# A change to a kernel

A Trainium2 kernel in raw Bass. Each change is traced through the code before it is run; then its result is given, and at the end why.

## The inputs

From the reference program:

~~~python
kernel_name = 'mk_xattn_ffn_d1_seqx_r8_17efa5'
~~~

The reference program's inputs, by name, type and shape:

~~~text
x: float32 [32, 64, 512]
ctx_4096: float32 [32, 64, 512]
L0_xattn_Wq: float32 [64, 64]
L0_xattn_bq: float32 [64]
L0_xattn_Wk: float32 [64, 64]
L0_xattn_bk: float32 [64]
L0_xattn_Wv: float32 [64, 64]
L0_xattn_bv: float32 [64]
L0_xattn_Wo: float32 [64, 64]
L0_xattn_bo: float32 [64]
L0_ffn_qweight: int32 [64, 512]
L0_ffn_qzeros: int32 [4, 64]
L0_ffn_scales: float16 [4, 512]
L0_ffn_g_idx: int32 [512]
L0_ffn_bias: float16 [512]
~~~

## The kernel

This version passes the check below. Parts that the changes do not touch are left out, as marked.

~~~python
from contextlib import ExitStack
import concourse.bass as bass
from concourse import mybir
F32 = mybir.dt.float32
BF16 = mybir.dt.bfloat16
F16 = mybir.dt.float16
I32 = mybir.dt.int32
ALU = mybir.AluOpType
ACT = mybir.ActivationFunctionType
AX = mybir.AxisListType
P = 128
B, C, T = 32, 64, 512
H, WIN = 8, 16
HD = C // H
HH = H // 2
PAIRS = 2
NB = 2 * PAIRS
STEPS = B // NB
QB = 16
KB = 32
NU = T // QB
LEFT = WIN // 2
TP = (NU - 1) * QB + KB
OCT = 8
NQ = NU // 4
NO = NU // OCT
CELLS = OCT * NB
SLOTS = 8
GROUPS, IN_F, OUT_F = 4, 512, 512
NIB = 8
KC = IN_F // P
EPS = 1e-5
MASKED = 1e30
SUM_LAG, NORM_LAG = 2, 3
TURN_LAG, REST_LAG, VALUE_LAG, TAKE_LAG = 4, 5, 6, 7
S_BANKS = 2
FILLED = (2, 6)
ENDING = 5
WARM = 2
LAST_ON_BANK = {0: 6, 1: 7}
LAST_PARTS = (slice(0, 6 * 64), slice(6 * 64, T))
class Step:
    def __init__(self, i, k):
        self.i, self.k = i, k
        self.par = k % 2
    def after(self, per, event=0):
        return self.i * (2 * per) + (self.k * per + event + 1)
    def before(self, per):
        return self.i * (2 * per) + self.k * per
    def shift(self, d):
        return Step(self.i, self.k + d)
def run_steps(eng, step, ending):
    step(Step(0, 0), False, False, True, True)
    step(Step(0, 1), False, True, True, True)
    for k in range(2, STEPS - 1):
        step(Step(0, k), True, True, True, True)
    step(Step(0, STEPS - 1), True, True, True, False, range(ENDING))
    ending(Step(0, STEPS - 1), Step(0, STEPS - 2))
def lagged(s, lag, cur, done, at):
    if s >= lag:
        return [(at, s - lag)] if cur else []
    return [(at.shift(-1), s - lag + SLOTS)] if done else []
def lagged_octet(s, lag, cur, done, at):
    return [(st, k // 2) for st, k in lagged(s, lag, cur, done, at) if k % 2 == 0]
def build(nc, x, ctx_in, wq, bq, wk, bk, wv, bv, wo, bo, qweight, qzeros, scales, g_idx, bias, out):
# ... lines 66 to 68 left out
    with ExitStack() as es:
        def sb(name, shape, dt=F32):
            return es.enter_context(nc.sbuf_tensor(name, shape, dt))
        def ps(name):
            return es.enter_context(nc.psum_tensor(name, [P, 512], F32))
        def sem(name):
            return es.enter_context(nc.semaphore(name))
# ... lines 76 to 79 left out
        rstd, shift, rstd2, shift2 = (sb(name, [P, PAIRS]) for name in ("rstd", "shift", "rstd2", "shift2"))
# ... lines 81 to 89 left out
        v_diag = sb("v_diag", [P, 2, NU, H, NB, HD], F16)
# ... lines 91 to 118 left out
        batch_of_row = sb("batch_of_row", [P, NB])
# ... lines 120 to 126 left out
        def carve(n, dt):
            taken[0] += 2 * n
            return scratch[:, taken[0] - 2 * n:taken[0]].bitcast(dt)
        part_i, part_f = carve(4, I32), carve(4, F32)
        col_i, col_f = carve(P, I32), carve(P, F32)
        ahead, before, beyond = carve(KB, F32), carve(KB, F32), carve(KB, F32)
# ... lines 133 to 136 left out
        s_pair = es.enter_context(nc.psum_tensor("ps_s", [P, 2, 512], F32))
        t_pair = es.enter_context(nc.psum_tensor("ps_t", [P, 2, 512], F32))
        ps_s = [s_pair[:, i, :] for i in range(S_BANKS)]
        ps_t = [t_pair[:, i, :] for i in range(2)]
        ps_o = es.enter_context(nc.psum_tensor("ps_o", [P, 2, 512], F32))
# ... lines 142 to 181 left out
        k_rest = sem("k_rest")
        q_zeroed = [sem(f"q_zeroed{i}") for i in range(2)]
        q_spread = [sem(f"q_spread{i}") for i in range(2)]
        k_zeroed = sem("k_zeroed")
        k_spread = sem("k_spread")
        vt_ready = sem("vt_ready")
        v_rest = sem("v_rest")
        v_diag_ready = sem("v_diag_ready")
        v_diag_first = sem("v_diag_first")
        scored = sem("scored")
        maxed = sem("maxed")
        shifted = sem("shifted")
        exped = sem("exped")
        halved = sem("halved")
        summed = sem("summed")
        inverted = sem("inverted")
        normed = sem("normed")
        turned = sem("turned")
        windowed = sem("windowed")
        p_main = sem("p_main")
        p_rest = sem("p_rest")
        valued = sem("valued")
        att_ready = sem("att_ready")
        wo_done = sem("wo_done")
# ... lines 206 to 219 left out
        N_FFN_LOADS = 3
        N_BIAS_LOADS = 4
        N_LATE_LOADS = 2
        SPREAD = 16 * H
        K_SPREAD = 16 * 2 * PAIRS
        def x_row(at, view):
            if isinstance(at.i, int):
                return view[2 * at.i + at.k]
            return view[bass.ds(at.i * 2 + at.k, 1), :, :, :].rearrange("n p q t -> (n p) q t")
        def bank_of_probs(k):
            return probs[:, k // 2, 4 * (k % 2):4 * (k % 2) + 4, :, :].rearrange("p u b w -> p (u b w)")
        def q_bank(at, pr):
            return ps_o[:, 0, :] if at.k == 0 and pr == 1 else ps_m[0][:, :]
        def k_bank(at, pr):
            return ps_o[:, 1, :] if at.k == 0 and pr == 1 else ps_m[1][:, :]
        def bias_halves(eng, tile, vector):
            for b in range(2):
                eng.dma_start(tile[b * C:(b + 1) * C, :], vector.rearrange("(h c) -> c h", c=HD).unsqueeze(2),
                              allow_slow_non_contiguous=True).then_inc(biases_in, 16)
# ... lines 239 to 248 left out
        def zeros_of_q(half):
            return q_diag[:, 2 * half:2 * half + 2, :, :, :].rearrange("p f u h t -> p (f u h t)").bitcast(F32)
        def zeros_of_k(par):
            return k_diag[par][:, :, :, :, :].rearrange("p q b a t -> p (q b a t)").bitcast(F32)
        def is_last(at):
            return at.k == STEPS - 1
        def turn_bank(at, q):
            return (ps_s if is_last(at) and q >= 6 else ps_t)[q % 2]
        def value_banks(at, o):
            return t_pair if is_last(at) and o == NO - 1 else ps_o
        def pt_of(at, q):
            if is_last(at) and q >= 6:
                return xn[:, q % 2, :].bitcast(F16).rearrange("p (a u c) -> p a u c", a=2, c=P)
            return pt[:, q % 2, :, :, :]
        def out_bank(at, pr):
            return (ps_s if is_last(at) else ps_m)[pr]
        def part_bank(pr, part):
            return (ps_s[pr], ps_o[:, pr, :])[part]
        def x1_of(at, pr):
            return (x_sb if is_last(at) else x1s[at.par])[:, pr, :]
        def x2_of(at, pr):
            return v_parts[1 - at.par][:, pr, 0:2 * T].bitcast(F32) if is_last(at) else x2[:, pr, :]
        def x2t_of(at, pr):
            return c_sb[:, pr, :].bitcast(F16) if is_last(at) else x2t[:, pr, :]
        def ff_of(at, pr):
            return k32[:, pr * T // 2:(pr + 1) * T // 2].bitcast(F16) if is_last(at) else ff16[:, pr, :]
        def of_head(at, o, h):
            rows = slice(h * NB * HD, (h + 1) * NB * HD)
            return (att[at.par][rows, 2 * o:2 * o + 2, :, :].rearrange("p q f (u t) -> p (q f u) t", t=QB),
                    value_banks(at, o)[rows, :, :].rearrange("p q (a h t) -> p (q a) h t", h=HH, t=QB)[:, :, h, :])
        block = es.enter_context(nc.Block())
        @block.sync
        def _(sp):
            def load_x(at):
                if at.k > 0:
                    sp.wait_ge(xn_ready, at.before(2))
                sp.dma_start(x_sb[:, :, :], x_row(at, x_v)).then_inc(x_in, 16)
            def load_c(at):
                if at.k > 0:
                    sp.wait_ge(k_done, at.before(2))
                    sp.wait_ge(v_done, at.before(2))
                sp.dma_start(c_sb[:, :, :], x_row(at, ctx_v)).then_inc(c_in, 16)
            def load_residual(at):
                if at.k > 0:
                    sp.wait_ge(x1_ready, at.before(2))
                sp.dma_start(xr_sb[:, :, :], x_row(at, x_v)).then_inc(xr_in, 16)
            def store(at, pr):
                sp.wait_ge(out_ready, at.after(2, pr))
                sp.dma_start(x_row(at, out_v)[:, pr, :], x1_of(at, pr)).then_inc(stored[pr], 16)
            def spread_q(at, half):
                sp.wait_ge(q_rest, at.after(2, 1))
                if at.k == 0:
                    sp.wait_ge(q_zeroed[half], 1)
                else:
                    sp.wait_ge(scored, at.shift(-1).after(8, 4 * half + 3))
                quarters_of_q(range(2 * half, 2 * half + 2), q_spread[half])
            def quarters_of_q(some, signal):
                rows = slice(some[0], some[-1] + 1)
                for h in range(H):
                    sp.dma_start(q_diag[h:P:H, rows, :, h, :].rearrange("p f u t -> p (f u) t"),
                                 q_parts[h:P:H, rows, :, :, :].rearrange("p f q a (u t) -> p (f q a u) t", t=QB)
                                 ).then_inc(signal, 16)
            def step(at, done2, done, cur, nxt):
                more = at.k + 2 < STEPS
                for s in range(SLOTS):
# ... lines 314 to 328 left out
            def twice(w):
                return w.unsqueeze(0).broadcast_to([2, C, w.shape[1]])
# ... lines 331 to 364 left out
        def _(pool):
# ... lines 366 to 372 left out
            def root(at, mv, var_done, rs, sh, rs_done):
                pool.wait_ge(var_done, at.after(4, 3))
                pool.tensor_tensor(rs[:, :], mv[:, :, 1], minus_half[:, :], ALU.pow).then_inc(rs_done, 1)
                pool.wait_ge(rs_done, at.after(2, 0))
                pool.tensor_tensor(sh[:, :], mv[:, :, 0], rs[:, :], ALU.mult).then_inc(rs_done, 1)
            def rest_of_q(at, pr):
                pool.wait_ge(q_out, at.after(2, pr))
                pool.tensor_tensor(q_parts[:, :, pr, 1, :], q32[:, :].rearrange("p (f t) -> p f t", f=4),
                                   q_parts[:, :, pr, 0, :], ALU.subtract).then_inc(q_rest, 1)
            def rest_of_k(at, pr):
                pool.wait_ge(k_out, at.after(2, pr))
                pool.tensor_tensor(k_parts[:, 1, pr, :], k32[:, :], k_parts[:, 0, pr, :],
                                   ALU.subtract).then_inc(k_rest, 1)
            def outputs(at, pr):
                if at.k == 0 and pr == 0:
                    pool.wait_ge(late_in, 16 * N_LATE_LOADS)
                pool.wait_ge(ff_out, at.after(2, pr))
                pool.tensor_tensor(ff_of(at, pr), ff_of(at, pr), bias_sb[:, :], ALU.add).then_inc(ff_biased, 1)
                pool.wait_ge(ff_biased, at.after(2, pr))
                pool.tensor_tensor(x1_of(at, pr), x1_of(at, pr), ff_of(at, pr), ALU.add).then_inc(out_ready, 1)
            def half_sums(at, o):
                pool.wait_ge(exped, at.after(8, 2 * o + 1))
                if at.k > 0 or o > 0:
                    pool.wait_ge(summed, at.before(NO) + o)
                src = probs[:, o, :, :, :].rearrange("p u b w -> p (u b) w")
                pool.tensor_tensor(half_sum[:, :, :], src[:, :, 0:KB // 2], src[:, :, KB // 2:KB],
                                   ALU.add).then_inc(halved, 1)
            def normalise(at, o):
                pool.wait_ge(inverted, at.after(NO, o))
                src = probs[:, o, :, :, :].rearrange("p u b w -> p (u b) w")
                pool.tensor_tensor(src, src, inv_sum[:, o % 2, :].unsqueeze(2).broadcast_to([P, CELLS, KB]),
                                   ALU.mult).then_inc(normed, 1)
            def step(at, done2, done, cur, nxt, slots=range(SLOTS)):
                for s in slots:
                    if cur and not done and s == 2:
                        root(at.shift(1), mean_var, x_var, rstd, shift, x_rstd)
                    for st, o in lagged_octet(s, SUM_LAG, cur, done, at):
                        half_sums(st, o)
                    if cur and s == 6 and at.k + 2 < STEPS:
                        root(at.shift(2), mean_var, x_var, rstd, shift, x_rstd)
                    for st, o in lagged_octet(s, NORM_LAG, cur, done, at):
                        normalise(st, o)
                    if done2 and nxt and s == 2:
                        outputs(at.shift(-2), 0)
                    if done2 and nxt and s == 6:
                        outputs(at.shift(-2), 1)
                    if done and s == 7:
                        root(at.shift(-1), mean_var2, x1_var, rstd2, shift2, x1_rstd)
                    if nxt and s in (3, 4):
                        rest_of_q(at.shift(1), s - 3)
                    if nxt and s in (4, 5):
                        rest_of_k(at.shift(1), s - 4)
            def root_of_last(pr):
                pool.wait_ge(last_var, 3 * (pr + 1))
                one = slice(pr, pr + 1)
                pool.tensor_tensor(rstd2[:, one], mean_var2[:, pr, 1:2], minus_half[:, one], ALU.pow).then_inc(last_rstd, 1)
                pool.wait_ge(last_rstd, 2 * pr + 1)
                pool.tensor_tensor(shift2[:, one], mean_var2[:, pr, 0:1], rstd2[:, one], ALU.mult).then_inc(last_rstd, 1)
            def ending(last, prev):
                normalise(last, 1)
                half_sums(last, 2)
                normalise(last, 2)
                half_sums(last, 3)
                normalise(last, 3)
                root(prev, mean_var2, x1_var, rstd2, shift2, x1_rstd)
                pool.wait_ge(x2_ready, prev.after(2, 1))
                root_of_last(0)
                root_of_last(1)
# ... lines 441 to 446 left out
        def _(act):
            def normed_rows(pr, src, dst, rs, sh, ready):
                act.activation(dst, src, ACT.Identity, scale=rs[:, pr:pr + 1],
                               bias=sh[:, pr:pr + 1]).then_inc(ready, 1)
            def norm_x(at):
                act.wait_ge(x_rstd, at.after(2, 1))
                act.wait_ge(q_done, at.before(2))
                for pr in range(PAIRS):
                    normed_rows(pr, x_sb[:, pr, :], xn[:, pr, :], rstd, shift, xn_ready)
            def norm_x1(at, pr):
                if is_last(at):
                    act.wait_ge(last_rstd, 2 * (pr + 1))
                    act.wait_ge(v_diag_ready, at.shift(-1).after(2, 1))
                else:
                    act.wait_ge(x1_rstd, at.after(2, 1))
                    if at.k > 0:
                        act.wait_ge(ft_done, at.shift(-1).after(2, pr))
                normed_rows(pr, x1_of(at, pr), x2_of(at, pr), rstd2, shift2, x2_ready)
            def lay_out(tile, n, rows, b):
                return act.activation(tile[rows, b * C:(b + 1) * C], w_rows[rows, n, :], ACT.Copy)
            act.wait_ge(half_ready, 1)
            act.activation(gate[:, :], minus_half[:, 0:1], ACT.Copy).then_inc(warmed, 1)
            bias_halves(act, bq_sb, bq)
            bias_halves(act, bk_sb, bk)
# ... lines 471 to 476 left out
            def weight_turned(n, tile):
                act.wait_ge(w_turned, n + 1)
                src, dst = (ps_s + ps_t)[n][:, 0:P], tile[:, :]
                if n < 2:
                    src = src.rearrange("p (b h c) -> p b h c", b=2, c=HD)
                    dst = dst.rearrange("p (b c h) -> p b h c", b=2, c=HD)
                act.activation(dst, src, ACT.Copy).then_inc(wt_copied, 1)
            weight_turned(0, wq_t)
            weight_turned(1, wk_t)
# ... lines 486 to 490 left out
            op.then_inc(laid, 1)
            def q_taken_out(at, pr):
                act.wait_ge(q_done, at.after(2, pr))
                if at.k == 0:
                    act.activation(q_parts[:, :, pr, 0, :], q_bank(at, pr).rearrange("p (f t) -> p f t", f=4),
                                   ACT.Identity, bias=bq_sb[:, 0:1]).then_inc(q_out, 1)
                    return
                act.wait_ge(q_rest, at.before(2) + pr)
                if at.k > 0 and pr == 0:
                    for half in range(2):
                        act.wait_ge(q_spread[half], at.before(SPREAD))
                act.activation(q32[:, :], ps_m[0][:, :], ACT.Identity, bias=bq_sb[:, 0:1])
                act.activation(q_parts[:, :, pr, 0, :], ps_m[0][:, :].rearrange("p (f t) -> p f t", f=4), ACT.Identity,
                               bias=bq_sb[:, 0:1]).then_inc(q_out, 1)
            def k_taken_out(at, pr):
                act.wait_ge(k_done, at.after(2, pr))
                if at.k == 0:
                    act.activation(k_parts[:, 0, pr, :], k_bank(at, pr), ACT.Identity,
                                   bias=bk_sb[:, 0:1]).then_inc(k_out, 1)
                    return
                act.wait_ge(k_rest, at.before(2) + pr)
                act.activation(k32[:, :], ps_m[1][:, :], ACT.Identity, bias=bk_sb[:, 0:1])
                if at.k > 0 and pr == 0:
                    act.wait_ge(k_spread, at.before(K_SPREAD))
                act.activation(k_parts[:, 0, pr, :], ps_m[1][:, :], ACT.Identity,
                               bias=bk_sb[:, 0:1]).then_inc(k_out, 1)
            def v_half_out(at, half):
                act.wait_ge(v_done, at.after(2, half))
                act.wait_ge(vt_ready, at.before(2))
                act.activation(v_pairs[:, 0, LEFT:LEFT + T, half], ps_m[half][:, :], ACT.Identity,
                               bias=bv_sb[:, half:half + 1]).then_inc(v_out, 1)
            def first_diagonal(at):
                act.wait_ge(vt_ready, at.after(2, 1))
                act.wait_ge(valued, at.before(8))
                blocks = slice(NU // 2, NU)
                src = v_parts[at.par][:, :, :].rearrange("p a (u h c) -> p a u h c", h=H, c=HD)[:, :, blocks]
                for a in range(2):
                    op = act.activation(v_diag[:, a, blocks, :, 0, :], src[:, a], ACT.Copy, scale=batch_of_row[:, 0:1])
                op.then_inc(v_diag_first, 1)
            def exp_bank(at, k):
                act.wait_ge(shifted, at.after(8, k))
                if at.k > 0:
                    act.wait_ge(turned, at.shift(-1).after(8, 2 * (k // 2) + 1))
                act.activation(bank_of_probs(k),
                               ps_s[k % S_BANKS][:, :], ACT.Exp, scale=float(HD) ** -0.5).then_inc(exped, 1)
            def window_bank(at, k):
                act.wait_ge(exped, at.after(8, k))
                act.activation(ps_s[k % S_BANKS][:, :].rearrange("p (c w) -> p c w", w=KB),
                               window[:, :].unsqueeze(1).broadcast_to([P, 16, KB]),
                               ACT.Copy, scale=-1.0).then_inc(windowed, 1)
            def main_of_probs(at, q):
                act.wait_ge(turned, at.after(8, q))
                if (at.k > 0 or q >= 2) and not (is_last(at) and q >= 6):
                    act.wait_ge(valued, at.before(8) + q - 1)
                act.activation(pt_of(at, q)[:, 0, :, :],
                               turn_bank(at, q)[:, :].rearrange("p (u c) -> p u c", c=P), ACT.Copy).then_inc(p_main, 1)
            def take_out(at, o):
                act.wait_ge(valued, at.after(8, 2 * o + 1))
                if o == 0 and at.k > 1:
                    act.wait_ge(wo_done, at.shift(-1).before(2))
                for h in range(HH):
                    op = act.activation(*of_head(at, o, h), ACT.Copy)
                op.then_inc(att_ready, 1)
            def main_of_x2t(at, pr):
                act.wait_ge(ft_done, at.after(2, pr))
                if at.k > 0 and not is_last(at):
                    act.wait_ge(ff_done, at.shift(-1).after(2, pr))
                act.activation(x2t_of(at, pr)[:, 0:T], out_bank(at, pr)[:, :], ACT.Copy).then_inc(ft_main, 1)
            def ffn_out(at, pr):
                act.wait_ge(ff_done, at.after(2, pr))
                if is_last(at):
                    act.wait_ge(k_rest, at.after(2, 1))
                elif at.k > 0:
                    act.wait_ge(out_ready, at.shift(-1).after(2, pr))
                act.activation(ff_of(at, pr), out_bank(at, pr)[:, :], ACT.Copy).then_inc(ff_out, 1)
            def step(at, done2, done, cur, nxt, slots=range(SLOTS)):
                for s in slots:
                    if done2 and s == 1:
                        main_of_x2t(at.shift(-2), 0)
                        main_of_x2t(at.shift(-2), 1)
                    if done2 and s in (2, 3):
                        ffn_out(at.shift(-2), s - 2)
                    if cur and not done and s == 2:
                        norm_x(at.shift(1))
                    if cur and s == 7 and at.k + 2 < STEPS:
                        norm_x(at.shift(2))
                    if nxt and s == 7:
                        window_bank(at, 6)
                    if nxt and s in (3, 4):
                        q_taken_out(at.shift(1), s - 3)
                    if nxt and s in (4, 5):
                        k_taken_out(at.shift(1), s - 4)
                    if nxt and s in (5, 6):
                        v_half_out(at.shift(1), s - 5)
                    if nxt and s == 6:
                        first_diagonal(at)
                    if cur and s == 7:
                        take_out(at, 0)
                    if cur:
                        exp_bank(at, s)
                    for st, o in lagged_octet(s, TAKE_LAG, cur, done, at):
                        if s < 7:
                            take_out(st, o)
                    for st, q in lagged(s, TURN_LAG, cur, done, at):
                        main_of_probs(st, q)
                    if cur and s == 2:
                        window_bank(at, 2)
                    if done and s == 7:
                        norm_x1(at.shift(-1), 0)
                        norm_x1(at.shift(-1), 1)
            def ending(last, prev):
                exp_bank(last, 5)
                take_out(prev, 3)
                main_of_probs(last, 1)
                exp_bank(last, 6)
                main_of_probs(last, 2)
                exp_bank(last, 7)
                take_out(last, 0)
                main_of_probs(last, 3)
                main_of_probs(last, 4)
                take_out(last, 1)
                main_of_probs(last, 5)
                main_of_probs(last, 6)
                main_of_probs(last, 7)
                norm_x1(prev, 0)
                take_out(last, 2)
                norm_x1(prev, 1)
                main_of_x2t(prev, 0)
                take_out(last, 3)
                main_of_x2t(prev, 1)
                ffn_out(prev, 0)
                norm_x1(last, 0)
                norm_x1(last, 1)
                main_of_x2t(last, 0)
                main_of_x2t(last, 1)
                ffn_out(prev, 1)
                ffn_out(last, 0)
                ffn_out(last, 1)
# ... lines 629 to 649 left out
            act.activation(wo_t[:, :, :], ps_t[1][:, :].rearrange("p (n c) -> p n c", c=P),
                           ACT.Copy).then_inc(wt_copied, 1)
            run_steps(act, step, ending)
        @block.vector
        def _(dve):
            counts = {}
            def in_order(signal, *instructions):
                for instruction in instructions:
                    counts[signal.name] = counts.get(signal.name, 0) + 1
                    instruction.then_inc(signal, 1)
                dve.wait_ge(signal, counts[signal.name])
            def statistics(pr, src, st, stats_done):
                dve.bn_stats(st[:, pr, :], src[:, pr, :]).then_inc(stats_done, 1)
            def aggregate(at, st, stats_done, mv, var_done):
                dve.wait_ge(stats_done, at.after(2, 1))
# ... lines 665 to 671 left out
                dve.tensor_scalar(mv[:, :, 1], mv[:, :, 1], EPS, None, ALU.add).then_inc(var_done, 1)
            def moments_x(at):
                dve.wait_ge(x_in, at.before(16) + 16)
                for pr in range(PAIRS):
                    statistics(pr, x_sb, stats, x_stats)
                aggregate(at, stats, x_stats, mean_var, x_var)
            def rest_of_first_q(pr):
                dve.wait_ge(q_out, pr + 1)
                dve.scalar_tensor_tensor(q_parts[:, :, pr, 1, :],
                                         q_bank(Step(0, 0), pr).rearrange("p (f t) -> p f t", f=4), bq_sb[:, 0:1],
                                         q_parts[:, :, pr, 0, :], ALU.add, ALU.subtract).then_inc(q_rest, 1)
            def rest_of_first_k(pr):
                dve.wait_ge(k_out, pr + 1)
                dve.scalar_tensor_tensor(k_parts[:, 1, pr, :], k_bank(Step(0, 0), pr), bk_sb[:, 0:1],
                                         k_parts[:, 0, pr, :], ALU.add, ALU.subtract).then_inc(k_rest, 1)
            def rest_of_v(at, half):
                dve.wait_ge(v_out, at.after(2, half))
                dve.scalar_tensor_tensor(v_pairs[:, 1, LEFT:LEFT + T, half], ps_m[half][:, :],
                                         bv_sb[:, half:half + 1], v_pairs[:, 0, LEFT:LEFT + T, half],
                                         ALU.add, ALU.subtract).then_inc(v_rest, 1)
            def turn_v(at, part):
                dve.wait_ge(v_rest if part else v_out, at.after(2, 1))
                keys = v_pairs[:, part, :, :].rearrange("p t e -> p (t e)").bitcast(I32)
                src = bass.AP(keys.tensor, keys.offset, [keys.ap[0], [QB, NU], [1, KB]])
                dst = v_parts[at.par][:, part, :].bitcast(I32).rearrange("p (u c) -> p u c", c=KB)
                dve.transpose(dst, src).then_inc(vt_ready, 1)
            def v_diagonals(at, part, batches):
                if batches[0] == 0 or part == 1 and batches[0] == 1:
                    dve.wait_ge(vt_ready, at.after(2, 1))
                    dve.wait_ge(valued, at.before(8) - (4 if part == 0 and at.k else 0))
                blocks = slice(part * NU // 2, (part + 1) * NU // 2)
                src = v_parts[at.par][:, :, :].rearrange("p a (u h c) -> p a u h c", h=H, c=HD)[:, :, blocks]
                for b in batches:
                    op = dve.tensor_scalar(v_diag[:, :, blocks, :, b, :], src, batch_of_row[:, b:b + 1], None, ALU.mult)
                if batches[-1] == NB - 1:
                    op.then_inc(v_diag_ready, 1)
            def maxima(at, k):
                dve.wait_ge(scored, at.after(8, k))
                dve.tensor_reduce(row_max[:, k % S_BANKS, :],
                                  ps_s[k % S_BANKS][:, :].rearrange("p (c w) -> p c w", w=KB),
                                  AX.X, ALU.max).then_inc(maxed, 1)
            def invert(at, o):
                dve.wait_ge(halved, at.after(NO, o))
                dve.tensor_reduce(row_sum[:, o % 2, :], half_sum[:, :, :], AX.X, ALU.add).then_inc(summed, 1)
                dve.wait_ge(summed, at.after(NO, o))
                if at.k > 0 or o >= 2:
                    dve.wait_ge(normed, at.before(NO) + o - 1)
                dve.reciprocal(inv_sum[:, o % 2, :], row_sum[:, o % 2, :]).then_inc(inverted, 1)
            def rest_of_probs(at, q):
                dve.wait_ge(p_main, at.after(8, q))
                dve.tensor_tensor(pt_of(at, q)[:, 1, :, :], turn_bank(at, q)[:, :].rearrange("p (u c) -> p u c", c=P),
                                  pt_of(at, q)[:, 0, :, :], ALU.subtract).then_inc(p_rest, 1)
# ... lines 724 to 734 left out
            def moments_x1(at, pr):
                dve.wait_ge(x1_ready, at.after(2, pr))
                statistics(pr, x1s[at.par], stats2, x1_stats)
                if pr == PAIRS - 1:
                    aggregate(at, stats2, x1_stats, mean_var2, x1_var)
            def rest_of_x2t(at, pr):
                dve.wait_ge(ft_main, at.after(2, pr))
                dve.tensor_tensor(x2t_of(at, pr)[:, T:2 * T], out_bank(at, pr)[:, :], x2t_of(at, pr)[:, 0:T],
                                  ALU.subtract).then_inc(ft_out, 1)
            def outputs(at, pr):
                if at.k == STEPS - 3 and pr == 0:
                    dve.wait_ge(out_ready, at.before(2))
                dve.wait_ge(ff_out, at.after(2, pr))
                dve.tensor_tensor(ff_of(at, pr), ff_of(at, pr), bias_sb[:, :], ALU.add).then_inc(ff_biased, 1)
                dve.wait_ge(ff_biased, at.after(2, pr))
                dve.tensor_tensor(x1_of(at, pr), x1_of(at, pr), ff_of(at, pr), ALU.add).then_inc(out_ready, 1)
# ... lines 751 to 764 left out
            def dequantise(c):
                if c == 0:
                    dve.wait_ge(words_in, 16 * KC)
                in_order(dequant, dve.tensor_scalar(words[c], words[c], shift_i[:, 0:1], 15,
                                                    ALU.logical_shift_right, ALU.bitwise_and))
                dve.wait_ge(spread, 2 * c + 1)
                in_order(dequant, dve.tensor_tensor(lev_h, words[c], ps_t[c % 2][:, :], ALU.subtract))
                dve.wait_ge(spread, 2 * c + 2)
                in_order(dequant, dve.tensor_tensor(w_ffn[:, c, :], lev_h, ps_o[:, c % 2, :], ALU.mult))
            def step(at, done2, done, cur, nxt, slots=range(SLOTS)):
                for s in slots:
                    if cur:
                        maxima(at, s)
                    if cur and not done and s < KC - 1:
                        dequantise(s + 1)
                    if done2 and s == 1:
                        rest_of_x2t(at.shift(-2), 0)
                        rest_of_x2t(at.shift(-2), 1)
                    if cur and not done and s == 1:
                        moments_x(at.shift(1))
                    if cur and s == 5 and at.k + 2 < STEPS:
                        moments_x(at.shift(2))
                    if nxt and s == 5:
                        rest_of_v(at.shift(1), 0)
                    if done and s == 0:
                        v_diagonals(at.shift(-1), 1, range(2, 3))
                        rest_of_probs(at.shift(-1), SLOTS - REST_LAG)
                    if done and s == 1:
                        rest_of_probs(at.shift(-1), SLOTS - REST_LAG + 1)
                        v_diagonals(at.shift(-1), 1, range(3, NB))
                    if done and s == 2:
                        turn_v(at, 0)
                        turn_v(at, 1)
                    if cur and s in (3, 4):
                        v_diagonals(at, 0, range(2 * s - 6, 2 * s - 4))
                    for st, o in lagged_octet(s, SUM_LAG, cur, done, at):
                        invert(st, o)
                    if nxt and s == 6:
                        rest_of_v(at.shift(1), 1)
                    for st, q in lagged(s, REST_LAG, cur, done and s > 1, at):
                        rest_of_probs(st, q)
                    if cur and s == 7:
                        v_diagonals(at, 1, range(1, 2))
                    if done and s in (6, 7):
                        residual(at.shift(-1), s - 6)
                        moments_x1(at.shift(-1), s - 6)
            def residual_of_last(last, pr, part):
                cols = LAST_PARTS[part]
                if pr == 0 and part == 0:
                    dve.wait_ge(xr_in, last.before(16) + 16)
                dve.wait_ge(last_out, 2 * part + pr + 1)
                dve.scalar_tensor_tensor(x1_of(last, pr)[:, cols], part_bank(pr, part)[:, cols], bo_sb[:, 0:1],
                                         xr_sb[:, pr, cols], ALU.add, ALU.add).then_inc(last_x1, 1)
                dve.wait_ge(last_x1, 2 * part + pr + 1)
                dve.bn_stats(last_stats[:, pr, part, :], x1_of(last, pr)[:, cols]).then_inc(last_moments, 1)
            def moments_of_last(prev, pr):
                dve.wait_ge(last_moments, 3 + pr)
                dve.wait_ge(x1_rstd, prev.after(2, 1))
                dve.memset(gate[:, :], 0.0)
                dve.bn_aggr(mean_var2[:, pr, :], last_stats[:, pr, :, :].rearrange("p a s -> p (a s)")).then_inc(last_var, 1)
                dve.wait_ge(last_var, 3 * pr + 1)
                dve.tensor_scalar(mean_var2[:, pr, 0:1], mean_var2[:, pr, 0:1], -1.0, None, ALU.mult).then_inc(last_var, 1)
                dve.tensor_scalar(mean_var2[:, pr, 1:2], mean_var2[:, pr, 1:2], EPS, None, ALU.add).then_inc(last_var, 1)
            def ending(last, prev):
                maxima(last, 5)
                rest_of_probs(last, 0)
                v_diagonals(last, 1, range(0, 2))
                maxima(last, 6)
                rest_of_probs(last, 1)
                invert(last, 2)
                maxima(last, 7)
                rest_of_probs(last, 2)
                v_diagonals(last, 1, range(2, NB))
                invert(last, 3)
                rest_of_probs(last, 3)
                residual(prev, 0)
                moments_x1(prev, 0)
                rest_of_probs(last, 4)
                residual(prev, 1)
                moments_x1(prev, 1)
                rest_of_probs(last, 5)
                rest_of_probs(last, 6)
                rest_of_probs(last, 7)
                outputs(prev.shift(-1), 0)
                rest_of_x2t(prev, 0)
                outputs(prev.shift(-1), 1)
                for part in range(2):
                    for pr in range(PAIRS):
                        residual_of_last(last, pr, part)
                        if part == 1:
                            moments_of_last(prev, pr)
                        if part == 1 and pr == 0:
                            rest_of_x2t(prev, 1)
                outputs(prev, 0)
                rest_of_x2t(last, 0)
                rest_of_x2t(last, 1)
                outputs(prev, 1)
                outputs(last, 0)
                outputs(last, 1)
# ... lines 864 to 898 left out
        def _(pe):
            def turn_weight(bank, n, tile):
                return pe.transpose(bank[:, n * P:(n + 1) * P], tile, ident[:, :])
            def idle_products():
                pe.matmul(ps_o[:, 0, :].rearrange("p (n c) -> p n c", c=P), ident[:, :],
                          ident[:, :].unsqueeze(1).broadcast_to([P, 4, P]), start=True, stop=True)
            def turn_first(n, tile):
                pe.wait_ge(laid, n + 1)
                turn_weight((ps_s + ps_t)[n], 0, tile).then_inc(w_turned, 1)
# ... lines 908 to 928 left out
            def bank_free(at, pr):
                if at.k > 0:
                    pe.wait_ge(v_rest, at.shift(-1).after(2, pr))
                if at.k > 2:
                    pe.wait_ge(ff_out, at.shift(-3).after(2, pr))
            def project_q(at, pr):
                pe.wait_ge(xn_ready, at.after(2, pr))
                if pr == 0:
                    bank_free(at, 0)
                elif at.k > 0:
                    pe.wait_ge(q_out, at.after(2, 0))
                pe.matmul(q_bank(at, pr), wq_t[:, :], xn[:, pr, :], start=True, stop=True).then_inc(q_done, 1)
            def project_k(at, pr):
                if pr == 0:
                    pe.wait_ge(c_in, at.before(16) + 16)
                    bank_free(at, 1)
                elif at.k > 0:
                    pe.wait_ge(k_out, at.after(2, 0))
                pe.matmul(k_bank(at, pr), wk_t[:, :], c_sb[:, pr, :], start=True, stop=True).then_inc(k_done, 1)
            def project_v(at, half):
                if at.k > 0:
                    pe.wait_ge(k_out if half else q_out, at.after(2, 1))
                else:
                    pe.wait_ge(k_rest if half else q_rest, 1)
                for pr in range(PAIRS):
                    last = pe.matmul(ps_m[half][pr * 64:pr * 64 + 64, :], wv_t[:, half * 64:half * 64 + 64],
                                     c_sb[:, pr, :], start=True, stop=True)
                last.then_inc(v_done, 1)
            def scores(at, k):
                bank = ps_s[k % S_BANKS]
                if k == 0:
                    pe.wait_ge(k_spread, at.before(K_SPREAD) + K_SPREAD)
                if at.k == 0 and k == 0:
                    pe.wait_ge(q_first, SPREAD)
                elif k in (0, 4) or at.k == 0 and k == 2:
                    pe.wait_ge(q_spread[k // 4], at.before(SPREAD) + SPREAD)
                freed, held = (at, k - S_BANKS) if k >= S_BANKS else (at.shift(-1), LAST_ON_BANK[k])
                if freed.k >= 0 and held in FILLED:
                    pe.wait_ge(windowed, freed.after(len(FILLED), FILLED.index(held)))
                else:
                    if freed.k >= 0:
                        pe.wait_ge(exped, freed.after(8, held))
                    pe.matmul(bank[:, :].rearrange("p (c w) -> p c w", w=KB), minus_ident[:, :],
                              window[:, :].unsqueeze(1).broadcast_to([P, 16, KB]),
                              start=True, stop=False, skip_group_check=True)
                for u in range(4):
                    blk = 4 * k + u
                    for pr in range(PAIRS):
                        cell = (u * PAIRS + pr) * 2 * KB
                        for qp, kp in ((0, 0), (0, 1), (1, 0)):
                            last = pe.matmul(bank[:, cell:cell + 2 * KB].rearrange("p (b w) -> p b w", b=2),
                                             q_diag[:, k // 2, (pr * 2 + qp) * NU // 4 + blk % (NU // 4), :, :]
                                             .rearrange("p h t -> p (h t)"),
                                             k_diag[at.par][:, pr, :, kp, blk * QB:blk * QB + KB],
                                             start=False, stop=False, skip_group_check=True)
                last.then_inc(scored, 1)
            def shift_scores(at, k):
                pe.wait_ge(maxed, at.after(8, k))
                pe.matmul(ps_s[k % S_BANKS][:, :].rearrange("p (c w) -> p c w", w=KB), minus_ident[:, :],
                          row_max[:, k % S_BANKS, :].unsqueeze(2).broadcast_to([P, 16, KB]),
                          start=False, stop=True, skip_group_check=True).then_inc(shifted, 1)
            def turn_probs(at, q):
                pe.wait_ge(normed, at.after(NO, q // 2))
                if is_last(at) and q >= 6:
                    pe.wait_ge(exped, at.after(8, q))
                elif at.k > 0 or q >= 2:
                    pe.wait_ge(p_rest, at.before(8) + q - 1)
                else:
                    pe.wait_ge(dequant, 3 * KC - 1 - 3 * (1 - q))
                for j in range(4):
                    last = pe.transpose(turn_bank(at, q)[:, j * P:(j + 1) * P],
                                        probs[:, q // 2, 4 * (q % 2) + j, :, :].rearrange("p b w -> p (b w)"),
                                        ident[:, :])
                last.then_inc(turned, 1)
            def values(at, q):
                if q in (0, NQ // 2):
                    pe.wait_ge(v_diag_ready, at.after(2, q // (NQ // 2)))
                if q == NQ // 2 and not is_last(at):
                    pe.wait_ge(v_diag_first, at.after(1))
                pe.wait_ge(p_rest, at.after(8, q))
                if (at.k > 0 or q >= 2) and not (is_last(at) and q >= 6):
                    pe.wait_ge(att_ready, at.before(NO) + q // 2)
                elif q == 0:
                    pe.wait_ge(dequant, 3 * KC)
                for half in range(2):
                    for j in range(4):
                        cell = (half * 4 + j) * 64
                        terms = ((0, 0), (0, 1), (1, 0))
                        for n, (vp, pp) in enumerate(terms):
                            last = pe.matmul(value_banks(at, q // 2)[:, q % 2, cell:cell + 64],
                                             v_diag[:, vp, 4 * q + j, half * HH:(half + 1) * HH, :, :]
                                             .rearrange("p h b c -> p (h b c)"),
                                             pt_of(at, q)[:, pp, j, half * 64:half * 64 + 64],
                                             start=n == 0, stop=n == len(terms) - 1)
                last.then_inc(valued, 1)
            def project_out(at, pr, nxt, quads=range(NQ)):
                pe.wait_ge(att_ready, at.after(NO, quads[-1] // 2))
                if is_last(at):
                    pe.wait_ge(p_rest, at.after(8, 6 + pr))
                elif nxt:
                    pe.wait_ge(v_rest, at.shift(2).after(2, pr))
                else:
                    pe.wait_ge(ff_out, at.shift(-1).after(2, pr))
                some = slice(quads[0], quads[-1] + 1)
                for half in range(2):
                    bank = part_bank(pr, quads[0] // 6) if is_last(at) else out_bank(at, pr)
                    last = pe.matmul(bank[:, quads[0] * 64:(quads[-1] + 1) * 64], wo_t[:, 2 * pr + half, :],
                                     att[at.par][:, some, half, :], start=half == 0, stop=half == 1)
                last.then_inc(last_out if is_last(at) else wo_done, 1)
            def turn_x2(at, pr):
                pe.wait_ge(x2_ready, at.after(2, pr))
                for c in range(KC):
                    last = pe.transpose(out_bank(at, pr)[:, c * P:(c + 1) * P], x2_of(at, pr)[:, c * P:(c + 1) * P], ident[:, :])
                last.then_inc(ft_done, 1)
            def feed_forward(at, pr):
                pe.wait_ge(ft_out, at.after(2, pr))
                for n in range(2 * KC):
                    last = pe.matmul(out_bank(at, pr)[:, :], x2t_of(at, pr)[:, n * P:(n + 1) * P], w_ffn[:, n % KC, :],
                                     start=n == 0, stop=n == 2 * KC - 1)
                last.then_inc(ff_done, 1)
            def step(at, done2, done, cur, nxt, slots=range(SLOTS)):
                for s in slots:
                    if cur and not done and s in (1, 2):
                        spread_groups(s + 1)
                    for st, q in lagged(s, VALUE_LAG, cur, done, at):
                        values(st, q)
                    if cur:
                        shift_scores(at, s)
                    for st, q in lagged(s, TURN_LAG, cur, done, at):
                        turn_probs(st, q)
                    if cur and s < SLOTS - 1:
                        scores(at, s + 1)
                    if done2 and s == 0:
                        turn_x2(at.shift(-2), 0)
                        turn_x2(at.shift(-2), 1)
                    if nxt and s == SLOTS - 1:
                        scores(at.shift(1), 0)
                    if done2 and s in (1, 2):
                        feed_forward(at.shift(-2), s - 1)
                    if nxt and s in (2, 3):
                        project_q(at.shift(1), s - 2)
                    if nxt and s in (3, 4):
                        project_k(at.shift(1), s - 3)
                    if nxt and s in (4, 5):
                        project_v(at.shift(1), s - 4)
                    if done and s in (5, 6):
                        project_out(at.shift(-1), s - 5, nxt)
            def ending(last, prev):
                values(prev, 7)
                shift_scores(last, 5)
                turn_probs(last, 1)
                scores(last, 6)
                values(last, 0)
                shift_scores(last, 6)
                turn_probs(last, 2)
                scores(last, 7)
                values(last, 1)
                shift_scores(last, 7)
                project_out(prev, 0, False)
                turn_probs(last, 3)
                values(last, 2)
                turn_probs(last, 4)
                project_out(prev, 1, False)
                values(last, 3)
                turn_probs(last, 5)
                turn_probs(last, 6)
                turn_probs(last, 7)
                values(last, 4)
                values(last, 5)
                turn_x2(prev, 0)
                values(last, 6)
                values(last, 7)
                for quads in (range(0, 6), range(6, NQ)):
                    for pr in range(PAIRS):
                        project_out(last, pr, False, quads)
                turn_x2(prev, 1)
                feed_forward(prev, 0)
                feed_forward(prev, 1)
                turn_x2(last, 0)
                turn_x2(last, 1)
                feed_forward(last, 0)
                feed_forward(last, 1)
# ... lines 1111 to 1129 left out
_INS = ['x', 'ctx_4096', 'L0_xattn_Wq', 'L0_xattn_bq', 'L0_xattn_Wk', 'L0_xattn_bk', 'L0_xattn_Wv', 'L0_xattn_bv',
        'L0_xattn_Wo', 'L0_xattn_bo', 'L0_ffn_qweight', 'L0_ffn_qzeros', 'L0_ffn_scales', 'L0_ffn_g_idx',
        'L0_ffn_bias']
def kernel(**inputs):
# ... lines 1134 to 1139 left out
    for name in _INS:
        a = _np.ascontiguousarray(inputs[name])
        arrays[f"in_{name}"] = a
        args.append(nc.dram_tensor(f"in_{name}", a.shape, _mybir.dt.from_np(a.dtype), kind="ExternalInput").ap())
    result = nc.dram_tensor("result", (B, C, T), F32, kind="ExternalOutput").ap()
# ... lines 1145 to 1148 left out
~~~

## The check

Each version is built for the chip and then run in the instruction-level simulator with its race detector on. The run must end, and the outputs must be finite and agree with the reference within bounds. A version can fail by a data race, a semaphore race, a deadlock, NaN or inf, wrong values, a read of memory that it has not written, or a refusal by the build. The simulator fills memory that was never written with NaN and refuses most reads of bytes that still belong to an earlier tile.

## Change 1, to the kernel above

~~~diff
--- before.py
+++ after.py
@@ -188,6 +188,7 @@
         v_rest = sem("v_rest")
         v_diag_ready = sem("v_diag_ready")
         v_diag_first = sem("v_diag_first")
+        v_diag_aside = sem("v_diag_aside")
         scored = sem("scored")
         maxed = sem("maxed")
         shifted = sem("shifted")
@@ -418,10 +419,11 @@
                         outputs(at.shift(-2), 1)
                     if done and s == 7:
                         root(at.shift(-1), mean_var2, x1_var, rstd2, shift2, x1_rstd)
-                    if nxt and s in (3, 4):
-                        rest_of_q(at.shift(1), s - 3)
-                    if nxt and s in (4, 5):
-                        rest_of_k(at.shift(1), s - 4)
+                    ahead = 0 if done else 1
+                    if nxt and s + ahead in (3, 4):
+                        rest_of_q(at.shift(1), s + ahead - 3)
+                    if nxt and s + ahead in (4, 5):
+                        rest_of_k(at.shift(1), s + ahead - 4)
             def root_of_last(pr):
                 pool.wait_ge(last_var, 3 * (pr + 1))
                 one = slice(pr, pr + 1)
@@ -519,14 +521,15 @@
                 act.wait_ge(vt_ready, at.before(2))
                 act.activation(v_pairs[:, 0, LEFT:LEFT + T, half], ps_m[half][:, :], ACT.Identity,
                                bias=bv_sb[:, half:half + 1]).then_inc(v_out, 1)
-            def first_diagonal(at):
+            def diagonal(at, part, b, signal):
                 act.wait_ge(vt_ready, at.after(2, 1))
-                act.wait_ge(valued, at.before(8))
-                blocks = slice(NU // 2, NU)
+                if at.k > 0:
+                    act.wait_ge(valued, at.before(8) - (0 if part else 4))
+                blocks = slice(part * NU // 2, (part + 1) * NU // 2)
                 src = v_parts[at.par][:, :, :].rearrange("p a (u h c) -> p a u h c", h=H, c=HD)[:, :, blocks]
                 for a in range(2):
-                    op = act.activation(v_diag[:, a, blocks, :, 0, :], src[:, a], ACT.Copy, scale=batch_of_row[:, 0:1])
-                op.then_inc(v_diag_first, 1)
+                    op = act.activation(v_diag[:, a, blocks, :, b, :], src[:, a], ACT.Copy, scale=batch_of_row[:, b:b + 1])
+                op.then_inc(signal, 1)
             def exp_bank(at, k):
                 act.wait_ge(shifted, at.after(8, k))
                 if at.k > 0:
@@ -570,20 +573,21 @@
                         main_of_x2t(at.shift(-2), 1)
                     if done2 and s in (2, 3):
                         ffn_out(at.shift(-2), s - 2)
-                    if cur and not done and s == 2:
+                    ahead = 0 if done else 1
+                    if cur and not done and s == 1:
                         norm_x(at.shift(1))
                     if cur and s == 7 and at.k + 2 < STEPS:
                         norm_x(at.shift(2))
                     if nxt and s == 7:
                         window_bank(at, 6)
-                    if nxt and s in (3, 4):
-                        q_taken_out(at.shift(1), s - 3)
-                    if nxt and s in (4, 5):
-                        k_taken_out(at.shift(1), s - 4)
-                    if nxt and s in (5, 6):
-                        v_half_out(at.shift(1), s - 5)
+                    if nxt and s + ahead in (3, 4):
+                        q_taken_out(at.shift(1), s + ahead - 3)
+                    if nxt and s + ahead in (4, 5):
+                        k_taken_out(at.shift(1), s + ahead - 4)
+                    if nxt and s + ahead in (5, 6):
+                        v_half_out(at.shift(1), s + ahead - 5)
                     if nxt and s == 6:
-                        first_diagonal(at)
+                        diagonal(at, 1, 0, v_diag_first)
                     if cur and s == 7:
                         take_out(at, 0)
                     if cur:
@@ -595,6 +599,8 @@
                         main_of_probs(st, q)
                     if cur and s == 2:
                         window_bank(at, 2)
+                    if at.k == 0 and s < 2:
+                        diagonal(at, 0, s, v_diag_aside)
                     if done and s == 7:
                         norm_x1(at.shift(-1), 0)
                         norm_x1(at.shift(-1), 1)
@@ -696,7 +702,7 @@
                 dst = v_parts[at.par][:, part, :].bitcast(I32).rearrange("p (u c) -> p u c", c=KB)
                 dve.transpose(dst, src).then_inc(vt_ready, 1)
             def v_diagonals(at, part, batches):
-                if batches[0] == 0 or part == 1 and batches[0] == 1:
+                if batches[0] == (1 if part else 2 if at.k == 0 else 0):
                     dve.wait_ge(vt_ready, at.after(2, 1))
                     dve.wait_ge(valued, at.before(8) - (4 if part == 0 and at.k else 0))
                 blocks = slice(part * NU // 2, (part + 1) * NU // 2)
@@ -775,13 +781,13 @@
                 for s in slots:
                     if cur:
                         maxima(at, s)
+                    if cur and not done and s == 0:
+                        moments_x(at.shift(1))
                     if cur and not done and s < KC - 1:
                         dequantise(s + 1)
                     if done2 and s == 1:
                         rest_of_x2t(at.shift(-2), 0)
                         rest_of_x2t(at.shift(-2), 1)
-                    if cur and not done and s == 1:
-                        moments_x(at.shift(1))
                     if cur and s == 5 and at.k + 2 < STEPS:
                         moments_x(at.shift(2))
                     if nxt and s == 5:
@@ -795,8 +801,10 @@
                     if done and s == 2:
                         turn_v(at, 0)
                         turn_v(at, 1)
-                    if cur and s in (3, 4):
+                    if done and cur and s in (3, 4):
                         v_diagonals(at, 0, range(2 * s - 6, 2 * s - 4))
+                    if cur and not done and s in (3, 4):
+                        v_diagonals(at, 0, range(s - 1, s))
                     for st, o in lagged_octet(s, SUM_LAG, cur, done, at):
                         invert(st, o)
                     if nxt and s == 6:
@@ -1003,6 +1011,8 @@
             def values(at, q):
                 if q in (0, NQ // 2):
                     pe.wait_ge(v_diag_ready, at.after(2, q // (NQ // 2)))
+                if at.k == 0 and q == 0:
+                    pe.wait_ge(v_diag_aside, 2)
                 if q == NQ // 2 and not is_last(at):
                     pe.wait_ge(v_diag_first, at.after(1))
                 pe.wait_ge(p_rest, at.after(8, q))
@@ -1065,12 +1075,13 @@
                         scores(at.shift(1), 0)
                     if done2 and s in (1, 2):
                         feed_forward(at.shift(-2), s - 1)
-                    if nxt and s in (2, 3):
-                        project_q(at.shift(1), s - 2)
-                    if nxt and s in (3, 4):
-                        project_k(at.shift(1), s - 3)
-                    if nxt and s in (4, 5):
-                        project_v(at.shift(1), s - 4)
+                    ahead = 0 if done else 1
+                    if nxt and s + ahead in (2, 3):
+                        project_q(at.shift(1), s + ahead - 2)
+                    if nxt and s + ahead in (3, 4):
+                        project_k(at.shift(1), s + ahead - 3)
+                    if nxt and s + ahead in (4, 5):
+                        project_v(at.shift(1), s + ahead - 4)
                     if done and s in (5, 6):
                         project_out(at.shift(-1), s - 5, nxt)
             def ending(last, prev):
~~~

### Trace

1. Hunks in order, touches only.
   - New semaphore `v_diag_aside`.
   - Pool `step`: `rest_of_q` and `rest_of_k` for the next step move one slot earlier when `done` is false (`q_parts`, `k_parts`, `q_rest`, `k_rest`).
   - ACT: `first_diagonal` becomes `diagonal(at, part, b, signal)`, which reads `v_parts`, writes `v_diag`, and waits on `vt_ready` and `valued`.
   - ACT `step`: `norm_x` at slot 1. `q_taken_out`, `k_taken_out` and `v_half_out` one slot earlier in step 0. `diagonal(at, 0, s, v_diag_aside)` in slots 0 and 1 of step 0.
   - DVE `v_diagonals`: the condition that guards its two waits.
   - DVE `step`: `moments_x` moves to slot 0. Step 0 writes only batches 2 and 3 of part 0.
   - PE `values`: waits for `v_diag_aside` at step 0, q = 0.
   - PE `step`: projections one slot earlier in step 0 (`ps_m`).

2. Names. `ahead` is also a carved tile of `build`. Each assignment stands inside a nested `step`, so it makes a local of that function, and those bodies use it only as an offset after it is set. `first_diagonal` has one printed caller, now replaced. The names close.

3. Does the earlier projection chain of step 0 deadlock?
   - DVE slot 0 issues `moments_x(1)`, which gives `x_var`.
   - Pool has no printed work in slots 0 and 1 of step 0. Its slot 2 begins with `root(1)`, ahead of `half_sums(0,0)`, so ACT `norm_x(1)` at slot 1 gets `x_rstd`.
   - That `norm_x` also needs `q_done` >= 2, from the two projections of step 0.
   - PE slot 1 reaches `project_q(1,0)` after `scores(0,2)`, which needs `exped` 1, given by ACT slot 0.
   - ACT slot 2 takes q pair 0 out. PE slot 2 `project_q(1,1)` needs `q_out` of pair 0, and ACT slot 3 takes pair 1 before `exp_bank(0,3)`.
   - `project_k` at PE slots 2 and 3 pairs with ACT slots 3 and 4. `project_v` at 3 and 4 pairs with ACT 4 and 5.
   - Pool takes the rests at slots 2, 3 and 3, 4, matching `q_out` and `k_out`.
   No cycle appears in printed lines. The `load_c` slot and parts of SP `step` are left out, so the arrival of `c_in` is not checked here.

4. Do the banks of `ps_m` stay safe? `project_q(1,0)` waits for `v_rest` >= 1 and `project_k(1,0)` for `v_rest` >= 2. `project_v(1,0)` waits for `q_out` 4, and `project_v(1,1)` for `k_out` 4. These are the same waits at an earlier slot. In step 0, DVE `rest_of_v(1,0)` stays at slot 5 and waits for `v_out` itself. Closed by those waits.

5. The new ACT diagonals in step 0.
   - Slot 0 writes batch 0 and slot 1 writes batch 1, blocks 0..15, both parts `a`. They wait for `vt_ready` >= 2.
   - No values matmul has run, so no `valued` wait is needed.
   - `v_diag_aside` ends at 2. PE `values(0,0)` waits for 2, and values 1..3 follow on the same queue.
   - DVE writes batches 2 and 3, which are disjoint bytes. Batch 3 raises `v_diag_ready` to 1.
   - Step 1's DVE overwrite of part 0 waits for `valued` >= 8 - 4 = 4, after those reads.
   - The scale `batch_of_row[:, b:b+1]` is a [P,1] operand of the kind already used for batch 0.
   Together these cover every batch of part 0.

6. The new condition: `batches[0] == (1 if part else 2 if at.k == 0 else 0)`. Evaluate every printed call.
   - Step 0, part 0, `range(2,3)`: 2 == 2, waits. `range(3,4)`: none, follows on the queue.
   - Steps k > 0, part 0, `range(0,2)`: 0 == 0, waits with `valued` >= 8k - 4. `range(2,4)`: none.
   - Part 1, `range(1,2)` at slot 7: 1 == 1, waits with `valued` >= 8k. `range(2,3)` and `range(3,4)` in the next step follow it.
   - Ending, `v_diagonals(last, 1, range(0, 2))`: part is 1 and `batches[0]` is 0, so 0 == 1 is false and neither wait is issued.
   The old condition opened with `batches[0] == 0`, so the old call did wait. The later ending call `range(2, NB)` waits in neither version.

7. What did the lost waits protect? `last` is k = 7.
   - The `vt_ready` wait of 16 was already met on DVE by the part 0 call in slot 3 of step 7.
   - The other was `valued` >= `before(8)` = 56, the end of `values(6,7)`. That call reads `v_diag[:, vp, 28..31, ...]`, all batches.
   - The unguarded call writes blocks 16..31 of batches 0 and 1, which includes blocks 28..31.

8. Does another line order the write after `values(6,7)`?
   - The part 0 call of step 7 waits only for 52.
   - DVE then runs `maxima(last,5)`, needing `scored` 62. PE issues `scores(7,5)` in slot 4, directly before the ending's `values(prev, 7)`, so this says nothing about it.
   - `rest_of_probs(last,0)` needs `p_main` 57. ACT's `main_of_probs(7,0)` waits for `turned` 57, and for `valued` >= 56 + 0 - 1 = 55. That proves `values(6,6)` finished, one short of 56.
   - `turn_probs(7,0)` is in PE slot 4, also before `values(6,7)`.
   - ACT's `take_out(prev, 3)` does wait for 56, but its first effect on DVE comes through `main_of_probs(last,1)`, and DVE's `rest_of_probs(last,1)` stands after the diagonal write.
   - The opposite order is also absent: `values(6,7)` waits for `p_rest` 56 and `att_ready` 27, both raised before the diagonal write.
   So a DVE write and PE reads of the same SBUF bytes have no edge between them.

9. Could batches 2 and 3 be affected too? The second call comes after `rest_of_probs(last,1)` and `rest_of_probs(last,2)`. `main_of_probs(last,1)` waits for `valued` >= 56, so those writes are ordered. The exposure is batches 0 and 1 only. As the Trainium skill's overview states, engines run in parallel and are ordered only through semaphores, so queue order on DVE gives no protection against PE.

10. Weighing. Step 0's reshuffle and the aside semaphore trace clean where printed. The new condition drops the only `valued` >= 56 edge ahead of the ending's first part 1 write, while `values(prev, 7)` may still be loading those weights. Every schedule lacks the edge, so the race detector should report it. Wrong values are only a timing-dependent consequence and rank behind it. The forecast is a data race on `v_diag` in the ending.

Verdict before the run: it fails with a data race (chance of passing: 4 in 100).

### Result

The version failed with a data race.

~~~text
RaceCondition: Single-core race (core 0)
READ(v_diag) without proper synchronization with prior op WRITE(v_diag) which is DVE instruction #431, but this READ is only synchronized with DVE instructions through #427.
Prior Instruction I-2547 : DVE TensorScalarPtr out=[dt.float16@v_diag_set+4104:[[16384, 128], [8192, 2], [32, 128], [1, 8]]] in=[dt.float16@v_parts1_set+1024:[[4096, 128], [2048, 2], [1, 1024]], dt.float32@batch_of_row_set+1:[[4, 128], [1, 1]]] op0=AluOpType.mult reverse0=False op1=AluOpType.bypass reverse1=False apply_transpose=False is_tensor_scalar_addr=False is_scalar_tensor_tensor=False is_tensor_tensor_scan=False negate_second_output=False 
Current Instruction I-6592 :  PE Matmult wait:S[att_ready]>=27 out=[dt.float32@ps_o_set+512:[[1024, 128], [1, 64]]] in=[dt.float16@pt_set+1024:[[2048, 128], [1, 64]], dt.float16@v_diag_set+7168:[[16384, 128], [1, 128]]] start_tensor_calc=True stop_tensor_calc=False tile_size=(128, 128) tile_position=(0, 0) 
~~~

## Trying a fix

Steps 6 to 8 found it: DVE #431 writes `v_diag` at 4104, block 16 of batch 1, from `v_parts1`, in `v_diagonals(last, 1, range(0, 2))`. The read at 7168 is block 28, and its `att_ready` >= 27 marks `values(6,7)`. That call needs its waits back.

~~~diff
--- before.py
+++ after.py
@@ -703,5 +703,5 @@
                 dve.transpose(dst, src).then_inc(vt_ready, 1)
             def v_diagonals(at, part, batches):
-                if batches[0] == (1 if part else 2 if at.k == 0 else 0):
+                if batches[0] == 0 or batches[0] == (1 if part else 2 if at.k == 0 else 0):
                     dve.wait_ge(vt_ready, at.after(2, 1))
                     dve.wait_ge(valued, at.before(8) - (4 if part == 0 and at.k else 0))
~~~

The ending's first part 1 call again waits for `valued` >= 56, so `values(6,7)` finishes before batches 0 and 1 are overwritten. No other printed call changes its waits. PE reaches `values(prev, 7)` first in its ending, and its `p_rest` 56 and `att_ready` 27 need no later DVE work, so no cycle arises. The remaining risk is a fault after this point that the race hid; the ending is otherwise as before the change. Chance of passing: 93 in 100.

The patched version passed the check.

The pass confirms that the restored wait orders the ending's write and that the earlier slots build and run; the patched version was not run on a chip. The patch cures the fault and keeps every move of the change. It only gives up the overlap of that write with `values(prev, 7)`, as the kernel before did. Moving the ending's first `v_diagonals` after `rest_of_probs(last, 1)` would also order it.

## Why change 1 failed

The rule that decides the case, that engines run in parallel and are ordered only through semaphores, is in the Trainium skill's overview. Before the change, the term `batches[0] == 0` in the condition protected these lines. A chip could load new weights into the old product and give wrong values; that was not run.

The trace in hindsight. The forecast was right. Steps 6 to 8 decided it, by evaluating the rewritten condition on the ending's call and by finding that the nearest other edge proves only 55. The result confirms step 9's exposure for batch 1; batch 0, which the message does not name, is written by the same unguarded call and has the same missing order. Step 3 left the arrival of `c_in` open because parts of the SP `step` are not printed. The patched version keeps the earlier projection slots, so its pass settles that doubt for the check.

To carry over. When a condition that guards waits is rewritten to match new argument ranges, evaluate it for every call, the separate ending included, and for each call that loses its waits find another edge that orders it after the same work, or show that no hazard needs one.
